# A change to a kernel

A Trainium2 kernel in raw Bass. Each change is traced through the code before it is run; then its result is given, and at the end why.

## The inputs

From the reference program:

~~~python
kernel_name = 'mk_prb_d2_jaxref_r8_d1cbe7'
~~~

The reference program's inputs, by name, type and shape:

~~~text
L0_attn_tokens: float32 [8, 512, 128]
L0_attn_wq: float32 [8, 128, 64]
L0_attn_wk: float32 [8, 128, 64]
L0_attn_wv: float32 [8, 128, 64]
L0_attn_wo: float32 [8, 64, 128]
L0_attn_w_lr: float32 [128, 2]
L0_attn_w_target: float32 [128, 128]
L0_attn_w_gates: float32 [128, 8]
L0_attn_rms_w: float32 [128]
L0_ffn_gate_w: float32 [16, 128]
L0_ffn_gate_bias: float32 [16]
L0_ffn_w1: float32 [16, 64, 128]
L0_ffn_w2: float32 [16, 128, 64]
L0_ffn_w3: float32 [16, 64, 128]
L0_ffn_ws1: float32 [64, 128]
L0_ffn_ws2: float32 [128, 64]
L0_ffn_ws3: float32 [64, 128]
L1_attn_Wq: float32 [128, 128]
L1_attn_Wk: float32 [128, 128]
L1_attn_Wv: float32 [128, 128]
L1_attn_Wo: float32 [128, 128]
L1_ffn_Wqkv: float32 [6, 128, 3072]
L1_ffn_q_scale: float32 [6, 64]
L1_ffn_k_scale: float32 [6, 64]
L1_ffn_Wo: float32 [6, 1024, 128]
L1_ffn_ln_g: float32 [6, 128]
L1_ffn_ln_b: float32 [6, 128]
L1_ffn_W1: float32 [6, 128, 682]
L1_ffn_b1: float32 [6, 682]
L1_ffn_W2: float32 [6, 341, 128]
L1_ffn_b2: float32 [6, 128]
~~~

## The kernel

This version passes the check below. Parts that the changes do not touch are left out, as marked.

~~~python
from contextlib import ExitStack
import numpy as np
import concourse.bass as bass
from concourse import mybir
F32 = mybir.dt.float32
BF16 = mybir.dt.bfloat16
ALU = mybir.AluOpType
ACT = mybir.ActivationFunctionType
AX = mybir.AxisListType
P = 128
D = 128
B, N = 8, 512
T = N // P
NEG = -1.0e30
BANKS, BANK = 8, 512
# ... lines 16 to 20 left out
HG = 4
DEPTH, HL, EL, WIN = 6, 16, 64, 32
INNER = HL * EL
PAIRSL = INNER // P
DI = int(D * 4 * 2 / 3)
CW = [114, 114, 113]
QK_SCALE = 8.0
# ... lines 28 to 33 left out
        self.at = {k: n + 1 for n, k in enumerate(self.keys)}
# ... lines 35 to 37 left out
    def prime(self, eng, but=0):
# ... lines 39 to 45 left out
    def wait(self, eng, it, key):
        if key not in self.past:
            eng.wait_ge(self.sem, self.value(it, key))
    def wait_before(self, eng, it, key):
        if key not in self.past:
            eng.wait_ge(self.sem, self.before(it, key))
    def done(self, ins, key):
        assert self.keys[self.sent % self.n] == key, (key, self.keys[self.sent % self.n])
        self.sent += 1
        ins.then_inc(self.sem, 1)
def settle(eng, passed):
    eng.sem_inc(passed, 1)
class Ring:
    def __init__(self, filled, slots, banks=BANKS):
        self.steps = Steps(filled, [key for key, _ in slots])
        self.banks = banks
        self.index = {key: n for n, (key, _) in enumerate(slots)}
        self.readers = [r for _, r in slots]
    def bank(self, key):
        return self.index[key] % self.banks
    def take(self, pe, it, key):
        n = self.index[key]
        if n >= self.banks:
            for steps, k in self.readers[n - self.banks]:
                steps.wait(pe, it, k)
        else:
            last = max(m for m in range(len(self.readers)) if m % self.banks == n % self.banks)
            for steps, k in self.readers[last]:
                steps.wait_before(pe, it, k)
        return self.bank(key)
# ... lines 76 to 92 left out
SUMS = 8
def by_vector(n):
    return n % T == 2
def causal_order(heads):
    units = units_of(heads)
    for n in range(len(units) + PV_LAG):
        if n < len(units):
            yield "score", n
        if n - TURN_LAG in range(len(units)):
# ... lines 102 to 108 stand in the diff
        yield
    yield from work
def project(t):
    return [("qk", t, j) for j in range(4)] + [("v", t, j) for j in range(2)]
# ... lines 113 to 123 stand in the diff
    at = [((n + 0.5) / len(x), key) for x in (a, b) for n, key in enumerate(x)]
    return [key for _, key in sorted(at, key=lambda p: p[0])]
# ... lines 126 to 132 stand in the diff
class Shared:
    def __init__(self, nc, ctx):
        def sb(name, shape, dt=F32):
            return ctx.enter_context(nc.sbuf_tensor(name, shape, dt))
# ... lines 137 to 143 stand in the diff
        self.state = sb("state", [P, B + 1, N + 1])
        self.psum = [ctx.enter_context(nc.psum_tensor(f"psum{b}", [P, BANK], F32)) for b in range(BANKS)]
def pass0(nc, io, sh, ctx):
    ident, identb, maskc, state, psum = sh.ident, sh.identb, sh.maskc, sh.state, sh.psum
    eps5, epst = sh.eps5, sh.epst
    def sb(name, shape, dt=F32):
        return ctx.enter_context(nc.sbuf_tensor(name, shape, dt))
    def sem(name):
        return ctx.enter_context(nc.semaphore(name))
# ... lines 153 to 159 stand in the diff
    rmsw, gbias = sb("rmsw", [P, 1]), sb("gbias", [P, EXPERTS])
    w1, w3 = sb("w1", [P, (EXPERTS + 1) * INTER]), sb("w3", [P, (EXPERTS + 1) * INTER])
    w2 = sb("w2", [P, CH0 + 1, D])
# ... lines 163 to 167 left out
    x, xn, tn = (sb(n, [P, T, D]) for n in ("x", "xn", "tn"))
    square = sb("square", [P, T, D])
    stats, mv = sb("stats", [P, T, 6]), sb("mv", [P, T, 2])
# ... lines 171 to 195 left out
    const_loaded, const_made, x_loaded, stored = sem("const_loaded"), sem("const_made"), sem("x_loaded"), sem("stored")
    measured = steps("measured", ["var1", "var", "ms"])
    normed = steps("normed", ["x1n", "xn", "tn"])
    maxed = steps("maxed", units)
    turned_v = steps("turned_v", [u for u in units if u[1] % 2 == 0])
    inverted = steps("inverted", units)
# ... lines 202 to 204 left out
    rooted = steps("rooted", ["rstd1", "rstd", "rrms"])
# ... lines 206 to 209 left out
    exped = steps("exped", units)
    turned_s = steps("turned_s", [u for u in units if u[1] % 2 == 1])
    silued = steps("silued", range(CH0 + 1))
    scaled = steps("scaled0", [u for u in units if not by_vector(u[1])])
    outs = steps("outs", [("a", p) for p in range(PAIRS0)] + [("b", 0)])
    link, rlink, passed = sem("link"), sem("rlink"), sem("passed")
# ... lines 216 to 234 left out
    ring = Ring(sem("filled"), slots, BANKS - 2)
# ... lines 236 to 245 left out
    with nc.Block() as block:
        @block.sync
        def _(sp):
# ... lines 249 to 253 left out
            sp.dma_start(tie16[:, :, :], io["tie16"].partition_broadcast(P)).then_inc(const_loaded, 16)
            sp.dma_start(tie4[:, :, :], io["tie4"].partition_broadcast(P)).then_inc(const_loaded, 16)
            sp.dma_start(w2[:, 0:CH0, :], io["w2"]).then_inc(const_loaded, 16)
            sp.dma_start(w2[0:INTER, CH0, :], io["ws2"]).then_inc(const_loaded, 16)
            def load_x(one):
                sp.dma_start(x[:, :, :], io["x"][one].rearrange("s (t p) d -> p (s t) d", p=P)).then_inc(x_loaded, 16)
            load_x(slice(0, 1))
            sp.sem_inc(stored, 16)
# ... lines 262 to 269 left out
            sp.wait_ge(stored, 16 * B + 16)
        @block.gpsimd
        def _(pool):
            for dst, value in ((eps5[:, :], 1e-5), (epst[:, :], float(np.finfo(np.float32).eps)),
                               (sh.lnt[:, :], LN_TINY_HALF), (qz[:, :, :], 0.0),
                               (v1z[:, :, :, :], 0.0), (state[:, :, :], 0.0)):
                nc.gpsimd.memset(dst, value).then_inc(const_made, 1)
# ... lines 277 to 283 stand in the diff
                    if by_vector(n):
                        continue
                    p = prob[:, n % PROBS, 0:(i + 1) * P]
                    inverted.wait(pool, it, (tag, n))
# ... lines 288 to 299 left out
        def _(pe):
# ... lines 301 to 303 left out
            pe.wait_ge(const_made, ALL_MADE)
            def take(it, key):
                return psum[ring.take(pe, it, key)]
# ... lines 307 to 314 left out
            def causal(it, tag, heads, q_of, k_of, v_of):
# ... lines 316 to 430 left out
            def copy(it, key, dst, src=None, scale=1.0):
                ps = full(it, key)
                copied.done(nc.scalar.activation(dst, ps[:, :] if src is None else src(ps), ACT.Copy, scale=scale),
                            key if key not in names else names[key])
# ... lines 435 to 511 left out
        def _(dve):
# ... lines 513 to 628 left out
            with dve.Fori(0, B) as it:
# ... lines 630 to 653 left out
                moved.done(V.tensor_tensor(sumout[:, :, :], ps[:, :].rearrange("p (t d) -> p t d", t=T), x1[:, :, :],
                                           ALU.add), "sum")
                chain.end()
def pass1(nc, io, sh, ctx):
# ... lines 658 to 664 stand in the diff
            return ctx.enter_context(nc.sbuf_tensor(name, shape, dt))
        self.wqkv, self.wol = sb("wqkv", [P, 3 * INNER]), sb("wol", [P, PAIRSL, D])
# ... lines 667 to 669 left out
        self.qks = sb("qks", [P, 2, EL])
        self.rot = sb("rot", [P, 4, T, EL])
        self.rots = sb("rots", [P, 4, T, EL])
        self.xw = sb("xw", [P, N + 1])
        self.xm = sb("xm", [P, N + 1])
# ... lines 675 to 690 stand in the diff
        self.x2, self.x2T = sb("x2", [P, T, D]), sb("x2T", [P, N])
# ... lines 692 to 706 stand in the diff
        found = lambda keys: [x for x in map(step_of, keys) if x is not None]
        keys = found(order)
        return Steps(sem(name), keys, set(found(BODY)) - set(keys))
    def place(*kinds, only=lambda where: True):
        return lambda key: key[1:] if key[0] in kinds and only(key[1:]) else None
# ... lines 712 to 715 left out
    scaled = sem("scaled")
    summed_rot = steps("summed_rot", place("qk"))
    rotated = Steps(sem("rotated"), [] if last_part else pieces, pieces if last_part else ())
    weighed = steps("weighed", place("s"))
    parts = steps("parts", place("qk"))
# ... lines 721 to 728 stand in the diff
    left = steps("left", last_of("y2", "state"))
    squared = steps("squared", place("qk"))
    vcopied = steps("vcopied", place("v"))
# ... lines 732 to 739 stand in the diff
    def readers(key):
        kind, at = key[0], key[1:]
        if kind == "qk":
            return [(squared, at)]
        if kind == "v":
            return [(vcopied, at)]
# ... lines 746 to 756 stand in the diff
            return [(mid, "xm")]
# ... lines 758 to 766 left out
    ring = Ring(sem("filledl"), [(key, readers(key)) for key in order])
    def wait_made(steps, eng, it, key, before):
# ... lines 769 to 776 stand in the diff
            def load_output(layer):
                sp.dma_start(wol[:, :, :], io["wol"][layer].rearrange("l (c p) d -> p (l c) d", p=P)).then_inc(o_loaded, 16)
            def load_ffn(layer):
                sp.dma_start(w1l[:, :], io["w1l"][layer].rearrange("l p n -> p (l n)")).then_inc(ffn_loaded, 16)
                for dst, name in ((lng, "lng"), (lnb, "lnb"), (b2l, "b2l")):
                    sp.dma_start(dst[:, :], io[name][layer].rearrange("l p -> p l")).then_inc(ffn_loaded, 16)
                at = 0
                for c, m in enumerate(CW):
                    sp.dma_start(w2l[0:m, c, :], io["w2l"][layer][:, at:at + m, :].rearrange("l p d -> p (l d)")
                                 ).then_inc(ffn_loaded, 16)
                    for a in range(2):
# ... lines 788 to 814 stand in the diff
            for s in (summed_rot, rotated, weighed):
                s.prime(pool)
            pool.sem_inc(scaled, 4)
            def work(it, s, key):
                kind, at = key[0], key[1:]
# ... lines 820 to 827 stand in the diff
                    for j in range(4):
                        ring.steps.wait(pool, it, ("t", (t - 1) % T, j))
# ... lines 830 to 836 stand in the diff
                        ring.steps.wait(pool, it, key)
# ... lines 838 to 856 stand in the diff
            with pool.Fori(0, DEPTH) as l:
# ... lines 858 to 869 stand in the diff
                        work(it, s, key)
# ... lines 871 to 880 stand in the diff
                    last = nc.tensor.matmul(ps[:, :], xw[:, t * P:(t + 1) * P], wqkv[:, col:col + BANK],
                                            start=True, stop=True)
                elif kind == "t":
                    wait_made(rotated, pe, it, at, t == T - 1)
# ... lines 885 to 925 stand in the diff
                    for c in range(PAIRSL):
                        last = nc.tensor.matmul(ps[:, :], wol[:, c, :], oTl[:, c, :],
                                                start=(c == 0), stop=(c == PAIRSL - 1))
                elif kind == "xt":
                    pe.wait_ge(ffn_loaded, rest_loads(l, s) * (16 * FFN_LOADS))
                    mid.wait(pe, it, "xm")
                    for c in range(T):
                        last = nc.tensor.transpose(ps[:, c * P:(c + 1) * P], xm[:, c * P:(c + 1) * P], ident[:, :])
                elif kind == "xn":
                    ffn.wait(pe, it, "x2")
                    for c in range(T):
                        last = nc.tensor.transpose(ps[:, c * P:(c + 1) * P], x2[:, c, :], ident[:, :])
                elif kind in ("gate", "up"):
                    if key == ("gate", 0):
                        ffn.wait(pe, it, "x2T")
                    col = (DI if kind == "gate" else 0) + sum(CW[:t])
                    last = nc.tensor.matmul(ps[0:CW[t], :], w1l[:, col:col + CW[t]], x2T[:, :], start=True, stop=True)
                else:
                    hidden.wait(pe, it, 2)
# ... lines 945 to 951 left out
            with pe.Fori(0, DEPTH) as l:
                with pe.Fori(0, B) as s:
                    it = l * B + s
                    pe.wait_ge(qkv_loaded, l * 48 + 48)
                    fetched.wait_before(pe, it, "xw")
                    for key in order:
# ... lines 958 to 972 stand in the diff
                    parts.wait(act, it, at)
                    n = 4 * t + at[1]
                    if n >= 2:
                        summed.wait(act, it, pieces[n - 2])
                    else:
# ... lines 978 to 984 stand in the diff
                        rooted.done(nc.scalar.activation(rn[:, t % 2, :], lns[:, :], ACT.Exp, scale=-0.5,
                                                         bias=sh.lnt[:, 0:1]), t)
# ... lines 987 to 1009 stand in the diff
                elif kind == "xt":
                    ffn.wait(act, it, "var")
                    chain.link(it, nc.scalar.activation(lnv[:, :], mv[:, :, 1], ACT.Ln, bias=sh.eps5[:, 0:1]))
                    rooted.done(nc.scalar.activation(rstd[:, :], lnv[:, :], ACT.Exp, scale=-0.5), "ffn")
                elif kind == "gate":
                    if t == 0:
                        act.wait_ge(ffn_loaded, rest_loads(l, s) * (16 * FFN_LOADS))
                    if t == 2:
                        hidden.wait(act, it, 0)
# ... lines 1019 to 1027 left out
            with act.Fori(0, DEPTH) as l:
                with act.Fori(0, B) as s:
                    it = l * B + s
                    for key in order:
                        read(it, l, s, key)
# ... lines 1033 to 1041 stand in the diff
            def unshift(ins_of, it_rows=((0, HALF, 0), (HALF, D, 1))):
                for a, b, d in it_rows:
                    last = ins_of(a, b, d)
                return last
            def sum_squares(it, piece):
                squared.wait(dve, it, piece)
# ... lines 1048 to 1057 stand in the diff
                if kind == "v" and at[1] == 0:
# ... lines 1059 to 1065 stand in the diff
                    j = at[1]
                    if t >= 2:
                        rotated.wait(dve, it, (t - 2, j))
# ... lines 1069 to 1095 stand in the diff
                        ALU.add)), "xm")
                elif kind == "xt":
# ... lines 1098 to 1104 left out
                    ffn.wait(dve, it, "var")
                    rooted.wait(dve, it, "ffn")
# ... lines 1107 to 1110 left out
                elif kind == "xn":
                    dve.wait_ge(ffn_loaded, rest_loads(l, s) * (16 * FFN_LOADS))
                    ffn.done(V.tensor_scalar(x2T[:, :], ps[:, :], lng[:, 0:1], lnb[:, 0:1], ALU.mult, ALU.add), "x2T")
                elif kind == "up":
                    m = CW[t]
                    gelued.wait(dve, it, t)
# ... lines 1117 to 1135 left out
def pass2(nc, io, sh, ctx):
    ident, state, psum = sh.ident, sh.state, sh.psum
    def sb(name, shape, dt=F32):
        return ctx.enter_context(nc.sbuf_tensor(name, shape, dt))
# ... lines 1140 to 1142 left out
    straight, turned, added, loaded, stored, passed = (sem(n) for n in ("straight", "turned", "added", "loaded",
                                                                         "stored2", "passed2"))
    tokens = "s (t p) d -> p (s t) d"
    with nc.Block() as block:
# ... lines 1147 to 1166 left out
        def _(pe):
# ... lines 1168 to 1175 left out
        def _(dve):
            dve.sem_inc(added, 1)
            with dve.Fori(0, B) as s:
# ... lines 1179 to 1181 left out
                nc.vector.tensor_tensor(out[:, :, :], psum[0][:, :].rearrange("p (t d) -> p t d", t=T), sums[:, :, :],
                                        ALU.add).then_inc(added, 1)
LINKS0 = 26
LINKS1 = 1
def build(nc, io):
    with ExitStack() as ctx:
        sh = Shared(nc, ctx)
# ... lines 1189 to 1194 left out
def rotary():
    f = np.float32
    half = np.arange(0, EL, 2, dtype=f)
# ... lines 1198 to 1202 left out
    power = (tok - N // 2) / (WIN // 2)
    scale = base[None, :] ** power[:, None].astype(np.float64)
# ... lines 1205 to 1218 stand in the diff
    a = {k: np.asarray(v) for k, v in inputs.items()}
    f = np.float32
    causal, window = masks()
    pick = np.zeros((EXPERTS, CH0, P), f)
    for e in range(EXPERTS):
        pick[e, e // 2, (e % 2) * INTER:(e % 2 + 1) * INTER] = 1.0
# ... lines 1225 to 1230 stand in the diff
        "x": a["L0_attn_tokens"],
        "wq0": flat(a["L0_attn_wq"]), "wk0": flat(a["L0_attn_wk"]), "wv0": flat(a["L0_attn_wv"]),
        "wo0": a["L0_attn_wo"].reshape(PAIRS0, P, D).transpose(1, 0, 2),
        "wgates": a["L0_attn_w_gates"], "wroute": a["L0_ffn_gate_w"].T,
        "rmsw": a["L0_attn_rms_w"].reshape(D, 1), "gbias": a["L0_ffn_gate_bias"],
        "w1": up(a["L0_ffn_w1"], a["L0_ffn_ws1"]), "w3": up(a["L0_ffn_w3"], a["L0_ffn_ws3"]),
# ... lines 1237 to 1243 stand in the diff
    arrays = {f"in_{k}": np.ascontiguousarray(v) for k, v in arrays.items()}
    nc = bacc.Bacc("TRN2", target_bir_lowering=False, num_devices=1)
    io = {k[3:]: nc.dram_tensor(k, v.shape, mybir.dt.from_np(v.dtype), kind="ExternalInput").ap()
          for k, v in arrays.items()}
    io["out"] = nc.dram_tensor("out", (B, N, D), F32, kind="ExternalOutput").ap()
    io["sums"] = nc.dram_tensor("sums", (B, N, D), F32, kind="Internal").ap()
# ... lines 1250 to 1252 left out
~~~

## The check

Each version is built for the chip and then run in the instruction-level simulator with its race detector on. The run must end, and the outputs must be finite and agree with the reference within bounds. A version can fail by a data race, a semaphore race, a deadlock, NaN or inf, wrong values, a read of memory that it has not written, or a refusal by the build. The simulator fills memory that was never written with NaN and refuses most reads of bytes that still belong to an earlier tile. The race detector takes semaphore waits and drains, with what follows from them, as order. Queue order serves between TensorE's matmuls and transposes, except in the row-tile case below; on another engine it does not order a compute instruction's write after an earlier compute instruction's read, whatever the distance. It also counts as data races, when nothing orders them, two engines on one PSUM bank and 32-partition quadrant, reads included; two matmuls from different row tiles of one tiling mode into one bank and quadrant; and two Pool instructions in which different Q7 cores both read or both write the same 16 partitions, the cores being counted from each operand's start partition. A wait on an engine's compute instruction covers its earlier compute instructions. Most reads of SBUF or PSUM bytes last written under another tensor's name are refused, padding included.

## Change 1, to the kernel above

~~~diff
--- before.py
+++ after.py
@@ -102,7 +102,9 @@
             yield "turn", n - TURN_LAG
         if n >= PV_LAG:
             yield "pv", n - PV_LAG
-SCORE_HEADS = [(0, 3), (3, 6), (6, 9), (9, 12), (12, 14), (14, 16)]
+PARITIES = 2
+WK = 2 * WIN
+MOVES = [6, 8, 8, 8]
 NEXT_AT = 8
 def later(n, work):
     for _ in range(n):
@@ -113,11 +115,11 @@
 def turn(t):
     return [("t", t, j) for j in range(4)]
 def score(t):
-    return [("s", t, g) for g in range(len(SCORE_HEADS))]
+    return [("s", t, p) for p in range(PARITIES)]
 def turn_probs(t):
-    return [("pt", t, k) for k in range(4)] + ([("pp", t)] if t else [])
+    return [("pt", t, k) for k in range(2)]
 def output(t):
-    return [("o", t, n) for n in range(2)]
+    return [("o", t, p) for p in range(PARITIES)]
 def hidden_chunks():
     return [(a, c) for c in range(3) for a in ("gate", "up")]
 def mix(a, b):
@@ -126,7 +128,7 @@
 BODY = (mix(project(0), turn(3) + turn_probs(2)) + score(3) + output(2)
         + mix(project(1), turn(0) + turn_probs(3)) + score(0) + output(3)
         + mix(project(2), turn(1) + [("y",)] + turn_probs(0)) + [("xt",)] + score(1) + output(0) + [("xn",)]
-        + mix(project(3), turn(2) + turn_probs(1)) + score(2)[:3] + hidden_chunks() + score(2)[3:] + output(1) + [("y2",)])
+        + mix(project(3), turn(2) + turn_probs(1)) + score(2) + hidden_chunks() + output(1) + [("y2",)])
 OF_LAST = (turn(3) + turn_probs(2) + score(3) + output(2) + turn_probs(3) + output(3)
            + [("y",), ("xt",), ("xn",)] + hidden_chunks() + [("y2",)])
 TRIPS = DEPTH * B
@@ -137,7 +139,7 @@
         self.ident = sb("ident", [P, P])
         self.identb = sb("identb", [P, P], BF16)
         self.maskc = sb("maskc", [P, P], BF16)
-        self.maskw = sb("maskw", [P, WIN + P], BF16)
+        self.maskw = sb("maskw", [P, 2, WK], BF16)
         self.eps5 = sb("eps5", [P, 1])
         self.epst = sb("epst", [P, 1])
         self.lnt = sb("lnt", [P, 1])
@@ -153,7 +155,7 @@
     def steps(name, keys):
         return Steps(sem(name), keys)
     GR = H0 + EXPERTS
-    maskc_f, maskw_f = sb("maskc_f", [P, P]), sb("maskw_f", [P, WIN + P])
+    maskc_f, maskw_f = sb("maskc_f", [P, P]), sb("maskw_f", [P, 2, WK])
     wq, wk, wv = (sb(n, [P, H0 * E0]) for n in ("wq", "wk", "wv"))
     wo = sb("wo", [P, PAIRS0, D])
     wgr = sb("wgr", [P, GR])
@@ -277,7 +279,7 @@
             pool.wait_ge(const_loaded, ALL_LOADED)
             nc.gpsimd.tensor_copy(identb[:, :], ident[:, :]).then_inc(const_made, 1)
             nc.gpsimd.tensor_copy(maskc[:, :], maskc_f[:, :]).then_inc(const_made, 1)
-            nc.gpsimd.tensor_copy(sh.maskw[:, :], maskw_f[:, :]).then_inc(const_made, 1)
+            nc.gpsimd.tensor_copy(sh.maskw[:, :, :], maskw_f[:, :, :]).then_inc(const_made, 1)
             scaled.prime(pool)
             def causal(it, tag, heads):
                 for n, (h, i) in enumerate(units_of(heads)):
@@ -658,7 +660,6 @@
     buf = Buffers(nc, ctx)
     transformer(nc, io, sh, buf, ctx, BODY)
     transformer(nc, io, sh, buf, ctx, OF_LAST)
-WK = WIN + P
 class Buffers:
     def __init__(self, nc, ctx):
         def sb(name, shape, dt=F32):
@@ -675,16 +676,16 @@
         self.sq = sb("sq", [P, 2, BANK])
         self.ss, self.ssc = sb("ss", [P, 2 * HL]), sb("ssc", [P, 2, 2 * HL])
         self.lns, self.rn = sb("lns", [P, 2 * HL]), sb("rn", [P, 2, 2 * HL])
-        self.cosd, self.sind = sb("cosd", [P, 2, 4, BANK]), sb("sind", [P, 2, 4, BANK])
+        self.cs = sb("cs", [P, 2, 4, 2, BANK])
         self.qk = sb("qk", [P, 4, BANK])
-        self.qzl = sb("qzl", [P, 2, HL, P])
-        self.kTl = sb("kTl", [P, PAIRSL, N])
-        self.vl = sb("vl", [P, T, INNER])
-        self.negmaxl = sb("negmaxl", [P, 2, HL])
-        self.probl = sb("probl", [P, 2, HL, WK])
-        self.pT = sb("pT", [P, HL, P])
-        self.pP = sb("pP", [P, HL, WIN])
-        self.suml, self.rs = sb("suml", [P, 2, HL]), sb("rs", [P, 2, HL])
+        self.qTl = sb("qTl", [P, 2, PAIRSL, P])
+        self.kTl = sb("kTl", [P, PAIRSL, WIN + N])
+        self.vl = sb("vl", [P, T, PARITIES, BANK])
+        self.vw = sb("vw", [P, 2, 3, BANK])
+        self.negmaxl = sb("negmaxl", [P, 2, PAIRSL, PARITIES])
+        self.probl = sb("probl", [P, 2, PAIRSL, PARITIES, WK])
+        self.pT = sb("pT", [P, PAIRSL, P])
+        self.suml, self.rs = sb("suml", [P, 2, PAIRSL, PARITIES]), sb("rs", [P, 2, PAIRSL, PARITIES])
         self.oTl = sb("oTl", [P, PAIRSL, N])
         self.stats, self.mv = sb("statsl", [P, T, 6]), sb("mvl", [P, T, 2])
         self.lnv, self.rstd = sb("lnvl", [P, T]), sb("rstdl", [P, T])
@@ -692,15 +693,16 @@
         self.gel, self.hf = sb("gel", [P, 2, N]), sb("hf", [P, 3, N])
         self.qkv_loaded, self.o_loaded, self.ffn_loaded, self.rot_loaded, self.made = (
             ctx.enter_context(nc.semaphore(n)) for n in ("qkv_loaded", "o_loaded", "ffn_loaded", "rot_loaded", "made"))
+        self.vmoved = [ctx.enter_context(nc.semaphore(f"vmoved{t}")) for t in range(T)]
 def transformer(nc, io, sh, buf, ctx, order):
     last_part = order is OF_LAST
     ident, identb, maskw, state, psum = sh.ident, sh.identb, sh.maskw, sh.state, sh.psum
     wqkv, wol, w1l, w2l, b1l, lng, lnb, b2l = buf.wqkv, buf.wol, buf.w1l, buf.w2l, buf.b1l, buf.lng, buf.lnb, buf.b2l
     qks, rot, rots, xw, xm, sq, ss, ssc = buf.qks, buf.rot, buf.rots, buf.xw, buf.xm, buf.sq, buf.ss, buf.ssc
-    lns, rn, cosd, sind, qk, qzl, kTl, vl = buf.lns, buf.rn, buf.cosd, buf.sind, buf.qk, buf.qzl, buf.kTl, buf.vl
-    negmaxl, probl, pT, pP, suml, rs, oTl, stats = buf.negmaxl, buf.probl, buf.pT, buf.pP, buf.suml, buf.rs, buf.oTl, buf.stats
+    lns, rn, cs, qk, qTl, kTl, vl, vw = buf.lns, buf.rn, buf.cs, buf.qk, buf.qTl, buf.kTl, buf.vl, buf.vw
+    negmaxl, probl, pT, suml, rs, oTl, stats = buf.negmaxl, buf.probl, buf.pT, buf.suml, buf.rs, buf.oTl, buf.stats
     mv, lnv, rstd, x2, x2T, gel, hf, qkv_loaded = buf.mv, buf.lnv, buf.rstd, buf.x2, buf.x2T, buf.gel, buf.hf, buf.qkv_loaded
-    o_loaded, ffn_loaded, rot_loaded, made = buf.o_loaded, buf.ffn_loaded, buf.rot_loaded, buf.made
+    o_loaded, ffn_loaded, rot_loaded, made, vmoved = buf.o_loaded, buf.ffn_loaded, buf.rot_loaded, buf.made, buf.vmoved
     def sem(name):
         return ctx.enter_context(nc.semaphore(name + ("_tail" if last_part else "")))
     def steps(name, step_of):
@@ -721,8 +723,9 @@
     summed = steps("summed", place("qk"))
     clamped = steps("clamped", lambda key: key[1] if key[0] == "v" and key[2] == 0 else None)
     maxed = steps("maxedl", place("s"))
-    turned_v = steps("turned_vl", place("pt", only=lambda where: where[1] % 2 == 0))
-    inverted = steps("invertedl", place("s"))
+    centered = steps("centered", place("s"))
+    totalled = steps("totalled", place("s"))
+    inverted = steps("invertedl", lambda key: key[1] if key[0] == "s" and key[2] == 1 else None)
     mid = steps("mid", last_of("y", "xm"))
     ffn = Steps(sem("ffn"), ["var", "x2", "x2T"])
     hidden = steps("hidden", lambda key: key[1] if key[0] == "up" else None)
@@ -732,8 +735,7 @@
     rooted = steps("rootedl", lambda key: "ffn" if key[0] == "xt" else key[1] if key[0] == "v" and key[2] == 1 else None)
     tcopied = steps("tcopied", place("t"))
     exped = steps("expedl", place("s"))
-    turned_s = steps("turned_sl", lambda key: (key[1], "pp") if key[0] == "pp" else
-                     key[1:] if key[0] == "pt" and key[2] % 2 else None)
+    turned = steps("turnedl", place("pt"))
     ocopied = steps("ocopied", place("o"))
     gelued = steps("gelued", lambda key: key[1] if key[0] == "gate" else None)
     link, rlink, passed = sem("linkl"), sem("rlinkl"), sem("passedl")
@@ -746,11 +748,9 @@
         if kind == "t":
             return [(tcopied, at)]
         if kind == "s":
-            return [(exped, at)]
+            return [(centered, at)]
         if kind == "pt":
-            return [(turned_s if at[1] % 2 else turned_v, at)]
-        if kind == "pp":
-            return [(turned_s, (at[0], "pp"))]
+            return [(turned, at)]
         if kind == "o":
             return [(ocopied, at)]
         if kind == "y":
@@ -769,8 +769,10 @@
         (steps.wait_before if before else steps.wait)(eng, it, key)
     rest_at = lambda l, s: bass.ds((s + B - 1) % B + 1 - (l * B + s + TRIPS - 1) // TRIPS, 1)
     rest_loads = lambda l, s: (l * B + s + B - 1) // B + 1
-    def keys0(t):
-        return (t * P - WIN, 0) if t else (0, WIN)
+    def values(t, w, p):
+        if (w, p) in ((1, 0), (3, 1)):
+            return vl[64 * p:64 * p + 64, t, p, :]
+        return vw[64 * p:64 * p + 64, t % 2, {0: 0, 2: 1}.get(w, 2), :]
     with nc.Block() as block:
         @block.sync
         def _(sp):
@@ -788,27 +790,57 @@
                         sp.dma_start(b1l[0:m, a, c:c + 1], io["b1l"][layer][:, a * DI + at:a * DI + at + m]
                                      .rearrange("l p -> p l")).then_inc(ffn_loaded, 16)
                     at += m
+            def load_qkv(layer):
+                sp.dma_start(wqkv[:, :], io["wqkv"][layer].rearrange("l p n -> p (l n)")).then_inc(qkv_loaded, 16)
+            def move_values(it, t):
+                vcopied.wait(sp, it, (t, 1))
+                settle(sp, passed)
+                ring.steps.wait(sp, it, ("o", (t + 2) % T, 1))
+                settle(sp, passed)
+                for p in range(PARITIES):
+                    r = 64 * p
+                    if t:
+                        sp.dma_start(vw[r:r + WIN, t % 2, 0, :], vl[P - WIN:P, t - 1, p, :]).then_inc(vmoved[t], 16)
+                    sp.dma_start(vw[r + WIN:r + WK, t % 2, 0, :], vl[0:WIN, t, p, :]).then_inc(vmoved[t], 16)
+                    sp.dma_start(vw[r:r + WK, t % 2, 1, :], vl[WIN:WIN + WK, t, p, :]).then_inc(vmoved[t], 16)
+                    other = 64 - r
+                    sp.dma_start(vw[r:r + WK, t % 2, 2, :], vl[other:other + WK, t, p, :]).then_inc(vmoved[t], 16)
             if last_part:
                 return
+            for t in range(T):
+                sp.sem_inc(vmoved[t], 16 * MOVES[t])
             sp.dma_start(rot[:, :, :, :], io["rot"]).then_inc(rot_loaded, 16)
             load_output(slice(0, 1))
             load_ffn(slice(0, 1))
+            load_qkv(slice(0, 1))
+            sp.wait_ge(made, 9)
             with sp.Fori(0, DEPTH) as l:
                 it = l * B
                 one = bass.ds(l, 1)
-                ring.steps.wait_before(sp, it, ("v", T - 1, 1))
-                settle(sp, passed)
-                sp.dma_start(wqkv[:, :], io["wqkv"][one].rearrange("l p n -> p (l n)")).then_inc(qkv_loaded, 16)
                 sp.wait_ge(scaled, l * 4 + 4)
                 settle(sp, passed)
                 sp.dma_start(qks[:, 0, :], io["qs"][one].to_broadcast([P, EL])).then_inc(qkv_loaded, 16)
                 sp.dma_start(qks[:, 1, :], io["ks"][one].to_broadcast([P, EL])).then_inc(qkv_loaded, 16)
+                move_values(it, 0)
+                move_values(it, 1)
                 ring.steps.wait(sp, it, ("y",))
                 settle(sp, passed)
                 load_output(one)
+                move_values(it, 2)
+                move_values(it, 3)
                 left.wait(sp, it, "state")
                 settle(sp, passed)
                 load_ffn(one)
+                with sp.Fori(1, B - 1) as s:
+                    for t in range(T):
+                        move_values(it + s, t)
+                for t in range(T - 1):
+                    move_values(it + B - 1, t)
+                ring.steps.wait(sp, it + B - 1, ("v", T - 1, 1))
+                settle(sp, passed)
+                load_qkv(bass.ds((l + 1) % DEPTH, 1))
+                move_values(it + B - 1, T - 1)
+            sp.wait_ge(qkv_loaded, DEPTH * 48 + 16)
         FFN_LOADS = 4 + 3 * 3
         @block.gpsimd
         def _(pool):
@@ -820,8 +852,10 @@
                 if kind == "qk":
                     t, j = at
                     parts.wait(pool, it, at)
-                    summed_rot.done(nc.gpsimd.tensor_tensor(cosd[:, t % 2, j, :], cosd[:, t % 2, j, :],
-                                                            sind[:, t % 2, j, :], ALU.add), at)
+                    halves = lambda a: a.rearrange("p (h two c) -> p h two c", two=2, c=EL // 2)
+                    own = halves(cs[:, t % 2, j, 0, :])
+                    summed_rot.done(nc.gpsimd.tensor_tensor(own, own, halves(cs[:, t % 2, j, 1, :])[:, :, ::-1, :],
+                                                            ALU.add), at)
                 elif kind == "v" and at[1] == 1:
                     t = at[0]
                     rooted.wait(pool, it, t)
@@ -830,7 +864,7 @@
                         summed_rot.wait(pool, it, (t, j))
                         rotated.done(nc.gpsimd.tensor_tensor(
                             qk[:, j, :].rearrange("p (h c) -> p h c", c=EL),
-                            cosd[:, t % 2, j, :].rearrange("p (h c) -> p h c", c=EL),
+                            cs[:, t % 2, j, 0, :].rearrange("p (h c) -> p h c", c=EL),
                             rn[:, t % 2, 8 * j:8 * j + 8].unsqueeze(2).to_broadcast([P, 8, EL]), ALU.mult), (t, j))
                     if t == T - 1:
                         left.wait_before(pool, it, "state")
@@ -838,19 +872,19 @@
                         settle(pool, passed)
                         fetched.done(nc.gpsimd.tensor_copy(
                             xw[:, :], state[:, bass.ds((s + 1) % B, 1), :].rearrange("p s n -> p (s n)")), "xw")
-                elif kind == "s":
-                    t, g = at
-                    a, b = SCORE_HEADS[g]
-                    _, c0 = keys0(t)
-                    inverted.wait(pool, it, at)
-                    p = probl[:, t % 2, a:b, c0:WK]
-                    weighed.done(nc.gpsimd.tensor_tensor(
-                        p, p, rs[:, t % 2, a:b].unsqueeze(2).to_broadcast([P, b - a, WK - c0]), ALU.mult), at)
+                elif kind == "s" and at[1] == 1:
+                    t = at[0]
+                    inverted.wait(pool, it, t)
+                    for k in range(2):
+                        p = probl[:, t % 2, 4 * k:4 * k + 4, :, :].rearrange("p c two k -> p (c two) k")
+                        r = rs[:, t % 2, 4 * k:4 * k + 4, :].rearrange("p c two -> p (c two)")
+                        weighed.done(nc.gpsimd.tensor_tensor(p, p, r.unsqueeze(2).to_broadcast([P, 8, WK]), ALU.mult), (t, k))
             if last_part:
                 for key in order:
                     work(0, 0, key)
                 return
-            for dst in (qzl[:, :, :, :], xm[:, :], qk[:, :, :], kTl[:, :, :], probl[:, :, :, :], vl[:, :, :], oTl[:, :, :]):
+            for dst in (qTl[:, :, :, :], xm[:, :], qk[:, :, :], kTl[:, :, :], probl[:, :, :, :, :], vl[:, :, :, :],
+                        vw[:, :, :, :], pT[:, :, :], oTl[:, :, :]):
                 nc.gpsimd.memset(dst, 0.0).then_inc(made, 1)
             nc.gpsimd.tensor_copy(xw[:, :], state[:, 0, :]).then_inc(fetched.sem, 1)
             pool.wait_ge(rot_loaded, 16)
@@ -858,12 +892,11 @@
                 pool.wait_ge(qkv_loaded, l * 48 + 48)
                 parts.wait_before(pool, l * B, pieces[-1])
                 for a in range(2):
-                    scale = qks[:, a, :].rearrange("p (two c) -> p two c", two=2)
-                    for b, own in ((2 * a, scale), (2 * a + 1, scale[:, ::-1, :])):
+                    scale = qks[:, a, :]
+                    for b in (2 * a, 2 * a + 1):
                         nc.gpsimd.tensor_tensor(
-                            rots[:, b, :, :].rearrange("p t (two c) -> p t two c", two=2),
-                            rot[:, b, :, :].rearrange("p t (two c) -> p t two c", two=2),
-                            own.unsqueeze(1).to_broadcast([P, T, 2, EL // 2]), ALU.mult).then_inc(scaled, 1)
+                            rots[:, b, :, :], rot[:, b, :, :],
+                            scale.unsqueeze(1).to_broadcast([P, T, EL]), ALU.mult).then_inc(scaled, 1)
                 with pool.Fori(0, B) as s:
                     it = l * B + s
                     for key in order:
@@ -871,10 +904,12 @@
         @block.tensor
         def _(pe):
             ring.steps.prime(pe)
-            pe.wait_ge(made, 7)
+            pe.wait_ge(made, 9)
             def fill(it, l, s, key):
+                kind, at = key[0], key[1:]
+                if kind in ("s", "o") and at[1] == 1:
+                    return
                 ps = psum[ring.take(pe, it, key)]
-                kind, at = key[0], key[1:]
                 t = at[0] if at else 0
                 if kind in ("qk", "v"):
                     col = (4 if kind == "v" else 0) * BANK + at[1] * BANK
@@ -885,41 +920,50 @@
                     for c in range(4):
                         last = nc.tensor.transpose(ps[:, c * P:(c + 1) * P], qk[:, at[1], c * P:(c + 1) * P], ident[:, :])
                 elif kind == "s":
-                    if at[1] == 0:
-                        tcopied.wait(pe, it, (t, 3))
-                    heads = range(*SCORE_HEADS[at[1]])
-                    k0, c0 = keys0(t)
-                    blocks = ps[:, 0:len(heads) * WK].rearrange("p (h k) -> p h k", k=WK)
-                    nc.tensor.matmul(blocks[:, :, c0:WK], identb[:, :],
-                                     maskw[:, c0:WK].unsqueeze(1).to_broadcast([P, len(heads), WK - c0]),
-                                     start=True, stop=False, skip_group_check=True)
-                    for n, h in enumerate(heads):
-                        last = nc.tensor.matmul(blocks[:, n, c0:WK], qzl[:, t % 2, h, :],
-                                                kTl[:, h // 2, k0:(t + 1) * P],
-                                                start=False, stop=(n == len(heads) - 1), skip_group_check=True)
+                    tcopied.wait(pe, it, (t, 3))
+                    banks = [ps, psum[ring.take(pe, it, ("s", t, 1))]]
+                    mask = sh.maskw[:, min(t, 1), :].unsqueeze(1).to_broadcast([P, PAIRSL, WK])
+                    for p in range(PARITIES):
+                        nc.tensor.matmul(banks[p][:, :].rearrange("p (c k) -> p c k", k=WK), identb[:, :], mask,
+                                         start=True, stop=False, skip_group_check=True)
+                    for c in range(PAIRSL):
+                        for w in range(4):
+                            for p in range(PARITIES):
+                                rows = slice(64 * p, 64 * p + 64)
+                                last = nc.tensor.matmul(
+                                    banks[p][WIN * w:WIN * w + WIN, c * WK:(c + 1) * WK],
+                                    qTl[rows, t % 2, c, WIN * w:WIN * w + WIN],
+                                    kTl[rows, c, t * P + WIN * w:t * P + WIN * w + WK],
+                                    start=False, stop=True, skip_group_check=True)
+                                if (c, w) == (PAIRSL - 1, 3):
+                                    ring.steps.done(last, ("s", t, p))
+                    return
                 elif kind == "pt":
-                    wait_made(weighed, pe, it, (t, next(g for g, (a, b) in enumerate(SCORE_HEADS) if b >= 4 * at[1] + 4)), t == 2)
+                    k = at[1]
+                    wait_made(weighed, pe, it, at, t == 2)
                     for c in range(4):
-                        last = nc.tensor.transpose(ps[:, c * P:(c + 1) * P], probl[:, t % 2, 4 * at[1] + c, WIN:WK], ident[:, :])
-                elif kind == "pp":
+                        last = nc.tensor.transpose(
+                            ps[:, c * P:(c + 1) * P],
+                            probl[:, t % 2, 4 * k + c, :, :].rearrange("p two k -> p (two k)"), ident[:, :])
+                elif kind == "o":
+                    turned.wait(pe, it, (t, 1))
+                    wait_made(vcopied, pe, it, (t, 1), t >= 2)
+                    pe.wait_ge(vmoved[t], (it + (1 if t >= 2 else 2)) * (16 * MOVES[t]))
+                    banks = [ps, psum[ring.take(pe, it, ("o", t, 1))]]
                     settle(pe, passed)
-                    for h in range(HL):
-                        last = nc.tensor.transpose(ps[0:WIN, h * WIN:(h + 1) * WIN], probl[0:WIN, t % 2, h, 0:WIN],
-                                                   ident[0:WIN, 0:WIN])
-                elif kind == "o":
-                    if at[1] == 0:
-                        turned_v.wait(pe, it, (t, 2))
-                        turned_s.wait(pe, it, (t, "pp" if t else 3))
-                        wait_made(vcopied, pe, it, (t, 1), t >= 2)
-                    for n, h in enumerate(range(8 * at[1], 8 * at[1] + 8)):
-                        half, col = slice(64 * (h % 2), 64 * (h % 2) + 64), n // 2 * P
-                        last = nc.tensor.matmul(ps[half, col:col + P], vl[:, t, h * EL:(h + 1) * EL], pT[:, h, :],
-                                                start=(n < 2), stop=(t == 0), skip_group_check=True)
-                    for n, h in enumerate(range(8 * at[1], 8 * at[1] + 8) if t else ()):
-                        half, col = slice(64 * (h % 2), 64 * (h % 2) + 64), n // 2 * P
-                        last = nc.tensor.matmul(ps[half, col:col + WIN], vl[P - WIN:P, t - 1, h * EL:(h + 1) * EL],
-                                                pP[P - WIN:P, h, :], start=False, stop=True, skip_group_check=True,
-                                                tile_position=(P - WIN, 64 * (h % 2)))
+                    for k in range(4):
+                        for w in range(4):
+                            for half in range(2):
+                                for p in range(PARITIES):
+                                    c = 2 * k + half
+                                    rows = slice(64 * p, 64 * p + 64)
+                                    last = nc.tensor.matmul(
+                                        banks[p][64 * half:64 * half + 64, k * P + WIN * w:k * P + WIN * w + WIN],
+                                        values(t, w, p)[:, c * EL:(c + 1) * EL], pT[rows, c, WIN * w:WIN * w + WIN],
+                                        start=True, stop=True, skip_group_check=True)
+                                    if (k, w, half) == (3, 3, 1):
+                                        ring.steps.done(last, ("o", t, p))
+                    return
                 elif kind == "y":
                     pe.wait_ge(o_loaded, rest_loads(l, s) * 16)
                     ocopied.wait(pe, it, (T - 1, 1))
@@ -958,15 +1002,20 @@
                         fill(it, l, s, key)
         @block.scalar
         def _(act):
-            for s in (squared, vcopied, rooted, tcopied, exped, turned_s, ocopied, gelued):
+            for s in (squared, vcopied, rooted, tcopied, exped, turned, ocopied, gelued):
                 s.prime(act)
-            act.wait_ge(made, 7)
+            act.wait_ge(made, 9)
             chain = Chain(act, rlink, 1 if last_part else T + 1)
             nc.scalar.preload_act_table_set(LN_EXP)
             def read(it, l, s, key):
                 kind, at = key[0], key[1:]
                 t = at[0] if at else 0
-                if kind in ("up", "y2", "y", "xn") or (kind == "pt" and at[1] % 2 == 0):
+                if kind in ("up", "y2", "y", "xn"):
+                    return
+                if kind == "s":
+                    centered.wait(act, it, at)
+                    x = probl[:, t % 2, :, at[1], :]
+                    exped.done(nc.scalar.activation(x, x, ACT.Exp), at)
                     return
                 ps = psum[ring.full(act, it, key)]
                 if kind == "qk":
@@ -978,7 +1027,7 @@
                         summed.wait_before(act, it, pieces[n - 2])
                     squared.done(nc.scalar.activation(sq[:, n % 2, :], ps[:, :], ACT.Square), at)
                 elif kind == "v":
-                    vcopied.done(nc.scalar.copy(vl[:, t, BANK * at[1]:BANK * (at[1] + 1)], ps[:, :]), at)
+                    vcopied.done(nc.scalar.copy(vl[:, t, at[1], :], ps[:, :]), at)
                     if at[1] == 1:
                         clamped.wait(act, it, t)
                         chain.link(it, nc.scalar.activation(lns[:, :], ssc[:, t % 2, :], ACT.Ln))
@@ -987,23 +1036,12 @@
                 elif kind == "t":
                     src = ps[:, :].rearrange("p (c n) -> p c n", n=P)
                     if at[1] < 2:
-                        dst = qzl[:, t % 2, 8 * at[1]:8 * at[1] + 8, :].rearrange("p (c two) n -> p c two n", two=2)
-                        nc.scalar.copy(dst[0:EL, :, 0, :], src[0:EL, :, :])
-                        last = nc.scalar.copy(dst[EL:P, :, 1, :], src[EL:P, :, :])
+                        last = nc.scalar.copy(qTl[:, t % 2, 4 * at[1]:4 * at[1] + 4, :], src)
                     else:
-                        last = nc.scalar.copy(kTl[:, 4 * at[1] - 8:4 * at[1] - 4, t * P:(t + 1) * P], src)
+                        last = nc.scalar.copy(kTl[:, 4 * at[1] - 8:4 * at[1] - 4, WIN + t * P:WIN + (t + 1) * P], src)
                     tcopied.done(last, at)
-                elif kind == "s":
-                    maxed.wait(act, it, at)
-                    _, c0 = keys0(t)
-                    for n, h in enumerate(range(*SCORE_HEADS[at[1]])):
-                        last = nc.scalar.activation(probl[:, t % 2, h, c0:WK], ps[:, n * WK + c0:(n + 1) * WK], ACT.Exp,
-                                                    bias=negmaxl[:, t % 2, h:h + 1], accum_out=suml[:, t % 2, h:h + 1])
-                    exped.done(last, at)
                 elif kind == "pt":
-                    turned_s.done(nc.scalar.copy(pT[:, 4 * at[1]:4 * at[1] + 4, :], ps[:, :].rearrange("p (h n) -> p h n", n=P)), at)
-                elif kind == "pp":
-                    turned_s.done(nc.scalar.copy(pP[P - WIN:P, :, :], ps[0:WIN, :].rearrange("p (h n) -> p h n", n=WIN)), (t, "pp"))
+                    turned.done(nc.scalar.copy(pT[:, 4 * at[1]:4 * at[1] + 4, :], ps[:, :].rearrange("p (h n) -> p h n", n=P)), at)
                 elif kind == "o":
                     ocopied.done(nc.scalar.copy(oTl[:, 4 * at[1]:4 * at[1] + 4, t * P:(t + 1) * P],
                                                 ps[:, :].rearrange("p (c n) -> p c n", n=P)), at)
@@ -1033,9 +1071,9 @@
                     chain.end()
         @block.vector
         def _(dve):
-            for s in (parts, summed, clamped, maxed, turned_v, inverted, mid, ffn, hidden, left):
+            for s in (parts, summed, clamped, maxed, centered, totalled, inverted, mid, ffn, hidden, left):
                 s.prime(dve)
-            dve.wait_ge(made, 7)
+            dve.wait_ge(made, 9)
             V = nc.vector
             chain = Chain(dve, link, LINKS1)
             HALF = D // 2
@@ -1048,10 +1086,14 @@
                 j = piece[1]
                 summed.done(V.tensor_reduce(ss[:, 8 * j:8 * j + 8], sq[:, j % 2, :].rearrange("p (h c) -> p h c", c=EL),
                                             AX.X, ALU.add), piece)
-            def invert(it, t, g):
-                a, b = SCORE_HEADS[g]
-                exped.wait(dve, it, (t, g))
-                inverted.done(V.reciprocal(rs[:, t % 2, a:b], suml[:, t % 2, a:b]), (t, g))
+            def center(it, t, p):
+                maxed.wait(dve, it, (t, p))
+                centered.done(V.tensor_tensor(
+                    probl[:, t % 2, :, p, :], psum[ring.bank(("s", t, p))][:, :].rearrange("p (c k) -> p c k", k=WK),
+                    negmaxl[:, t % 2, :, p].unsqueeze(2).to_broadcast([P, PAIRSL, WK]), ALU.add), (t, p))
+            def total(it, t, p):
+                exped.wait(dve, it, (t, p))
+                totalled.done(V.tensor_reduce(suml[:, t % 2, :, p], probl[:, t % 2, :, p, :], AX.X, ALU.add), (t, p))
             def read(it, l, s, key):
                 kind, at = key[0], key[1:]
                 t = at[0] if at else 0
@@ -1059,7 +1101,7 @@
                     sum_squares(it, (t, 3))
                     summed.wait(dve, it, (t, 3))
                     clamped.done(V.tensor_scalar(ssc[:, t % 2, :], ss[:, :], 1e-24, TINY, ALU.max, ALU.mult), t)
-                if kind in ("v", "t", "pp", "o", "gate") or (kind == "pt" and at[1] % 2):
+                if kind in ("v", "t", "pt", "o", "gate"):
                     return
                 ps = psum[ring.full(dve, it, key)]
                 if kind == "qk":
@@ -1069,27 +1111,22 @@
                     else:
                         rotated.wait_before(dve, it, (t + 2, j))
                     table = 2 * (j // 2)
-                    heads = ps[:, :].rearrange("p (h two c) -> p h two c", two=2, c=EL // 2)
-                    by_head = lambda a: a.rearrange("p (h c) -> p h c", c=EL)
-                    wide = lambda a: a.unsqueeze(1).to_broadcast([P, 8, EL])
-                    V.tensor_tensor(by_head(cosd[:, t % 2, j, :]), by_head(ps[:, :]), wide(rots[:, table, t, :]), ALU.mult)
-                    halves = lambda a: a.rearrange("p h (two c) -> p h two c", two=2)
-                    parts.done(V.tensor_tensor(halves(by_head(sind[:, t % 2, j, :])), heads[:, :, ::-1, :],
-                                               halves(wide(rots[:, table + 1, t, :])), ALU.mult), at)
+                    twice = ps[:, :].unsqueeze(1).to_broadcast([P, 2, BANK]).rearrange("p i (h c) -> p i h c", c=EL)
+                    by_head = rots[:, table:table + 2, t, :].unsqueeze(2).to_broadcast([P, 2, 8, EL])
+                    parts.done(V.tensor_tensor(cs[:, t % 2, j, :, :].rearrange("p i (h c) -> p i h c", c=EL),
+                                               twice, by_head, ALU.mult), at)
                     if j:
                         sum_squares(it, (t, j - 1))
                 elif kind == "s":
-                    _, c0 = keys0(t)
-                    a, b = SCORE_HEADS[at[1]]
-                    nh = b - a
-                    blocks = ps[:, 0:nh * WK].rearrange("p (h k) -> p h k", k=WK)
-                    maxed.done(V.tensor_reduce(negmaxl[:, t % 2, a:b], blocks[:, :, c0:WK], AX.X, ALU.max, negate=True), at)
-                    if at[1]:
-                        invert(it, t, at[1] - 1)
-                    if at[1] == len(SCORE_HEADS) - 1:
-                        invert(it, t, at[1])
-                elif kind == "pt":
-                    turned_v.done(V.tensor_copy(pT[:, 4 * at[1]:4 * at[1] + 4, :], ps[:, :].rearrange("p (h n) -> p h n", n=P)), at)
+                    maxed.done(V.tensor_reduce(negmaxl[:, t % 2, :, at[1]], ps[:, :].rearrange("p (c k) -> p c k", k=WK),
+                                               AX.X, ALU.max, negate=True), at)
+                    if at[1] == 1:
+                        for p in range(PARITIES):
+                            center(it, t, p)
+                        for p in range(PARITIES):
+                            total(it, t, p)
+                        totalled.wait(dve, it, (t, 1))
+                        inverted.done(V.reciprocal(rs[:, t % 2, :, :], suml[:, t % 2, :, :]), t)
                 elif kind == "y":
                     mid.done(unshift(lambda a, b, d: V.tensor_tensor(
                         xm[a:b, d:N + d], ps[a:b, :], state[a:b, rest_at(l, s), d:N + d].rearrange("p s n -> p (s n)"),
@@ -1205,14 +1242,16 @@
     scale = np.concatenate([scale, scale], -1)
     cos, sin = np.cos(freqs), np.sin(freqs)
     sin[:, :EL // 2] *= -1
-    tables = np.stack([QK_SCALE * cos * scale, QK_SCALE * sin * scale, cos / scale, sin / scale])
+    of_source = lambda a: np.concatenate([a[:, EL // 2:], a[:, :EL // 2]], -1)
+    tables = np.stack([QK_SCALE * cos * scale, of_source(QK_SCALE * sin * scale), cos / scale, of_source(sin / scale)])
     return np.ascontiguousarray(tables.reshape(4, T, P, EL).transpose(2, 0, 1, 3).astype(f))
 def masks():
     q, k = np.arange(P)[:, None], np.arange(P)[None, :]
     causal = np.where(k <= q, 0.0, NEG)
-    r = np.arange(WIN + P)[None, :] - WIN
-    window = np.where((r <= q) & (q <= r + WIN), 0.0, NEG)
-    return causal.astype(np.float32), window.astype(np.float32)
+    r, own = np.arange(WK)[None, :], q % WIN
+    later = np.where((own <= r) & (r <= own + WIN), 0.0, NEG)
+    first = np.where((q < WIN) & (r < WIN), NEG, later)
+    return causal.astype(np.float32), np.stack([first, later], 1).astype(np.float32)
 def kernel(**inputs):
     from concourse import bacc
     from concourse.bass_utils import run_bass_kernel_spmd
@@ -1225,6 +1264,10 @@
     earlier = lambda n: np.tril(np.ones((n, n), f), -1)
     flat = lambda w: w.transpose(1, 0, 2).reshape(D, H0 * E0)
     up = lambda w, shared: np.concatenate([w.reshape(EXPERTS * INTER, D), shared], 0).T
+    by_parity = lambda w: w.reshape(DEPTH, D, PAIRSL, PARITIES, EL).transpose(0, 1, 3, 2, 4).reshape(DEPTH, D, INNER)
+    wqkv = a["L1_ffn_Wqkv"]
+    wqkv = np.concatenate([wqkv[:, :, :2 * INNER], by_parity(wqkv[:, :, 2 * INNER:])], -1)
+    wol = a["L1_ffn_Wo"].reshape(DEPTH, PAIRSL // 2, 2, PARITIES, EL, D).transpose(0, 3, 1, 2, 4, 5).reshape(DEPTH, INNER, D)
     arrays = {
         "ident": np.eye(P, dtype=f), "maskc": causal, "maskw": window, "sel": pick,
         "tie16": earlier(EXPERTS), "tie4": earlier(GROUPS), "rot": rotary(),
@@ -1237,7 +1280,7 @@
         "w2": a["L0_ffn_w2"].transpose(0, 2, 1).reshape(CH0, P, D).transpose(1, 0, 2), "ws2": a["L0_ffn_ws2"].T,
         "wq1": a["L1_attn_Wq"].T, "wk1": a["L1_attn_Wk"].T, "headmask": np.repeat(np.eye(H1, dtype=f), E1, axis=0),
         "wv1": a["L1_attn_Wv"].T, "wo1": a["L1_attn_Wo"].T,
-        "wqkv": a["L1_ffn_Wqkv"], "qs": a["L1_ffn_q_scale"], "ks": a["L1_ffn_k_scale"], "wol": a["L1_ffn_Wo"],
+        "wqkv": wqkv, "qs": a["L1_ffn_q_scale"], "ks": a["L1_ffn_k_scale"], "wol": wol,
         "lng": a["L1_ffn_ln_g"], "lnb": a["L1_ffn_ln_b"], "w1l": a["L1_ffn_W1"], "b1l": a["L1_ffn_b1"],
         "w2l": a["L1_ffn_W2"], "b2l": a["L1_ffn_b2"],
     }
~~~

### Trace

1. The hunks in order.
 - Constants: `PARITIES`, `WK = 64`, `MOVES`. Scores and outputs become keys per parity, pt has two keys, pp is gone, and BODY keeps score(2) whole.
 - `maskw` becomes [P,2,64], and its copy follows.
 - Buffers: `cs` replaces cosd/sind, `qTl` replaces qzl, `kTl` gains WIN columns, `vl`, `probl` and `suml` go by parity, `vw` is new, `pP` is gone. `buf.vmoved[0..3]` are new semaphores shared by both transformer calls.
 - Steps: `centered`, `totalled` and `turned` are new; `inverted` goes by t. Ring readers change to match.
 - SP: `load_qkv` is prefetched; `move_values` is a set of DMAs from vl to vw.
 - Pool: the half swap moves into the add, weighing is in halves, there are nine memsets, and the scale is straight.
 - PE: s and o fill two banks under one key. ACT: exp runs in SBUF. DVE: max, center, total, reciprocal.
 - Host: tables, masks, and Wqkv and Wol permuted.

2. Space. qzl 16 KiB becomes qTl 8; probl 20 becomes 16; pP loses 2; vw adds 12; kTl adds 1. The net is about −1 KiB, so nothing grows.

3. Is the algebra right? For window w the key of column r is 32w−32+r and the query is 32w+own, so `(own <= r) & (r <= own + WIN)` keeps distances 0 to 32. `kTl` columns `t*P + WIN*w` carry the WIN offset, so they are those keys. Values: (1,0) needs keys 0..63 on partitions 0..63, and (3,1) needs 64..127 on 64..127, both direct. Slot 2 takes `other = 64 - r`, which is 64 for p=0 (w=3) and 0 for p=1 (w=1). Head 2c+p with c=2k+half sits at (p,k,half,e) in the o banks, and the `wol` transpose (0,3,1,2,4,5) gives the same order. For the rotary, `of_source` puts the sine at the source index, where the straight scale is the source's scale; the Pool add swaps the halves. All agree.

4. Do row tiles share a PSUM bank? In s, `rows = slice(64*p, 64*p+64)` writes `banks[p]`, and in o likewise, so the two row tiles keep to two banks. The mask matmul uses all 128 rows, another tiling mode, and its start sets the bits of all 512 columns in all quadrants. The start=False scores then add. In o every matmul starts afresh and none accumulates, so cleared bits do no harm. Output starts of 0/32/64/96 are the column tiles the Trainium skill allows.

5. Softmax order at t. DVE: maxed(t,0), maxed(t,1), center 0 and 1 each after `maxed.wait`, total after `exped.wait`, reciprocal after `totalled.wait(t,1)`. ACT exp follows `centered.wait`. The bank's reader is centered, which comes after maxed on DVE. probl slot t%2 is rewritten only after the s(t) fill, which follows pt(t−2) on PE: score(3) after pt(1), score(0) after pt(2), score(1) after pt(3), score(2) after pt(0). pt waits on weighed, which follows inverted, so rs and negmaxl are covered too. suml at t+2 follows exped(t+2), hence centered(t+2), which is behind the reciprocal of t. ACT at s,0 waits on a center that DVE issues at s,1, but PE fills both banks at s,0, so no cycle forms.

6. Initialization: nine memsets, and the waits `made, 9` match, SP's included. For t=0 the first 32 rows of slot 0 hold zeros or t=2's old finite values, and the `first` mask makes their weights zero.

7. qkv_loaded: 16 at first, then 32 per layer for qs and ks and 16 for the next wqkv. At layer l that gives 48l+48, and the final 6·48+16 matches. The prefetch waits for ("v",3,1) of the last trip, which PE fills after its own qkv wait.

8. Moves in the main loop. There are 3 DMAs per parity at t=0 and 4 otherwise, so 6 and 8: `MOVES` matches. move(t) waits for o((t+2)%4,1) before overwriting vw slot t%2; in BODY order o2, o3, o0, o1 that is the last reader. vl[0] is rewritten in trip it+1 after PE passed o(0) and o(1), which waited vmoved[0] and vmoved[1]. vl[1] follows o(2), and vl[2] follows o(3). SP's order move0, move1, y, move2, move3 fits PE's order, with no deadlock.

9. vmoved values. At t=0, trip 0: `(0+2)*96 = 192`, which is the 96 primed by `sp.sem_inc` plus six DMAs. At t=2, trip 0: `(0+1)*128 = 128`, the priming alone, and vw holds zeros. At t=2, trip 47: 48·128, the priming plus 47 moves, i.e. trip 46's. So trip 47's own move of t=2 is awaited only by a forty-ninth wait, at 49·128 = 6272. Likewise t=3.

10. Who makes that forty-ninth wait? The tail, OF_LAST, runs output(2) and output(3). Its Steps and ring use fresh semaphores (`"_tail" if last_part`), so their `it` must be 0, as the printed Pool line `work(0, 0, key)` has it. PE's tail call itself is in lines left out, but it waits on the same fresh-counted Steps, and a value of 48 would never be met there. `rest_loads(l, s)` counts by l*B+s instead of `it`, so that shared load semaphores can follow the tail with l=DEPTH. The vmoved wait does not: `(it + (1 if t >= 2 else 2)) * (16 * MOVES[t])` with it=0 gives 128. vmoved belongs to `buf`, is not renewed, and stands far above 128 already, so the wait passes at once.

11. Does anything else order trip 47's moves before the tail's matmuls? SP's last lines are `load_qkv(...)`, `move_values(it + B - 1, T - 1)` and `sp.wait_ge(qkv_loaded, ...)`. That wait names another semaphore, and the move of t=3 is issued after the load it covers. `wait_made(vcopied, ...)` concerns ACT's copy, not the DMA. The end of the block can follow SP's issue, but issue is not completion: the Trainium skill makes the full completion increment the sign that the data has landed and says a shared queue does not order DMAs. pass0 ends with an explicit `sp.wait_ge(stored, ...)` for its own DMAs. So the tail's o(3) reads `vw[..., 1, ...]` while the final DMA writes to it are unordered with the read; o(2) at slot 0 has no wait on its moves either.

12. Weighing. The main loop, layouts, mask and builder shapes hold as printed. The fault is the handover to the tail: a stale threshold on a shared semaphore. If the DMAs happen to land early the values are right, yet the accesses stay unordered, so the race report comes before any wrong value. The remaining doubt is the unprinted PE tail call and what the end of a block does with DMAs in flight. The forecast is a data race on `vw` between SP's last value moves and the tail's output matmuls.

Verdict before the run: it fails with a data race (chance of passing: 21 in 100).

### Result

The version failed with a data race.

~~~text
RaceCondition: Single-core race (core 0)
READ(vw) without proper synchronization with prior op WRITE(vw) that updates vmoved3 to 6160, but this READ only waited on vmoved3 >= 6144. The prior op is SDMA packets on HWDGE queue of SP (qSPDynamicHW) engines 0,1,2,3,4,5,6,7,8,9,10,11,12,13,14,15 (#1590 on engine 0).
Prior Instruction I-5169 :  SP DMACopy out=[dt.float32@vw_set+1536:[[3072, 32], [1, 512]]] in=[dt.float32@vl_set+395264:[[4096, 32], [1, 512]]] queue=qSPDynamicHW mode=Copy oob_is_err=True cce_op=AluOpType.bypass single_packet=False ant_dge_precooked=False  update:S[vmoved3]+=16
Current Instruction I-7402 :  PE Matmult out=[dt.float32@psum4_set:[[512, 64], [1, 32]]] in=[dt.float32@pT_set:[[1024, 64], [1, 32]], dt.float32@vw_set+1536:[[3072, 64], [1, 64]]] start_tensor_calc=True stop_tensor_calc=True tile_size=(64, 64) tile_position=(0, 0) 
~~~

## Trying a fix

Steps 9 to 11 found this fault. The last DMAs of t=3 start by raising `vmoved3` from 6144 to 6160. The tail's first `o` matmul on `vw` slot 1 (offset 1536) inherits only trip 47's wait for 6144. The tail needs 49·128 = 6272.

~~~diff
--- before.py
+++ after.py
@@ -949,5 +949,5 @@
                     turned.wait(pe, it, (t, 1))
                     wait_made(vcopied, pe, it, (t, 1), t >= 2)
-                    pe.wait_ge(vmoved[t], (it + (1 if t >= 2 else 2)) * (16 * MOVES[t]))
+                    pe.wait_ge(vmoved[t], ((TRIPS if last_part else it) + (1 if t >= 2 else 2)) * (16 * MOVES[t]))
                     banks = [ps, psum[ring.take(pe, it, ("o", t, 1))]]
                     settle(pe, passed)
~~~

The tail now waits for 6272 on `vmoved[2]` and `vmoved[3]`: one priming and 48 moves of 128 each, so the wait can be met and covers every value move. The loop's thresholds stay unchanged, and no buffer grows. The loop had already run to the tail without a report. What remains is a later tail hazard or a wrong value that this race hid. Chance of passing: 86 in 100.

The patched version passed the check.

The run confirms that 6272 is reached and that the report on `vw` is gone; the patched version was not run on a chip. The patch cures the fault: the tail now waits for the whole last move of t=2 and of t=3. It gives up no part of the change: the tail's output matmuls merely can no longer begin before those DMAs land. The same line serves both, and the loop's thresholds are unchanged.

## Why change 1 failed

The deciding rule is in the Trainium skill's DMA page: data has landed only when the full completion increment has arrived. A wait on a shared count must therefore count every transfer whose bytes the reader needs and that no other wait covers, here the last move. `sp.wait_ge(qkv_loaded, ...)` could not stand in for it, since the last move is issued after that load.

Before the change, PE read `vl` directly, with no DMA in between, and ACT's copies had `vcopied` and, for the tail, the end of the loop's block. The missing order is real, so a chip could read stale `vw` bytes; not run.

The trace in hindsight. Steps 9 to 11 decided it, with the right pair and the right counts. Step 10 inferred the unprinted tail call; the message settles that its threshold was too low, and the patched `vmoved` wait does not depend on which `it` the call passes.

Step 2 is false: "probl 20 becomes 16" should be 8 KiB (2·8·2·64·4 bytes). pT's fall from 8 to 4 KiB was omitted, so "about −1 KiB" is about −13.

Step 11's "o(2) at slot 0 has no wait on its moves either" holds for PE's own waits, but a race there is doubtful. Those moves precede `load_qkv`, whose increments the DMA page orders after earlier writes of the same engines, so SP's final wait likely covers them if the unprinted block end orders PE after SP. The message names only slot 1.

To carry over. When a semaphore is shared by a loop and a tail whose own step counts restart, check that the tail's threshold counts from the semaphore's running total, including the last trip's DMAs.
